# GpSimd ordering in the mode-mixing phase: staging of the per-mode weight slices and the hi/lo conversion of the spectrum

A Trainium2 kernel in raw Bass, reviewed for correctness before it was run.

## The reference

~~~python
import numpy as np
import jax
import jax.numpy as jnp
def _softmax(x, axis=-1):
    return jax.nn.softmax(x, axis=axis)
def _gelu(x):
    return jax.nn.gelu(x, approximate=True)
def _silu(x):
    return jax.nn.silu(x)
def _sigmoid(x):
    return jax.nn.sigmoid(x)
def _layernorm(x, axis=-1, eps=1e-5):
    m = jnp.mean(x, axis=axis, keepdims=True)
    v = jnp.var(x, axis=axis, keepdims=True)
    return (x - m) / jnp.sqrt(v + eps)
def _scatter_add(tgt, idx, src, axis=0):
    return tgt.at[idx].add(src)
def _segment_sum(src, seg, n):
    return jax.ops.segment_sum(src, seg, n)
kernel_name = 'mk_conv_preact_d2_conv_nchw128_cc8285'
def setup_inputs(seed: int = 0):
    np.random.seed(seed)
    _w = jnp.asarray
    def _rec_inputs():
        import jax
        import jax.numpy as jnp
        _gk = jax.random.key(seed)
        x = 0.000266 + 1 * jax.random.normal(jax.random.fold_in(_gk, 1), (8, 128, 128, 128), jnp.float32)
        return x
    x = _rec_inputs()
    def _L0_conv_setup():
        import jax, jax.numpy as jnp
        import numpy as np
        FILTER_SIZE = 6
        LRELU_UPSAMPLE = 2
        SAMPLING_RATE = 128
        CUTOFF = 64
        HALF_WIDTH = 32
        SLOPE = 0.01
        UP = LRELU_UPSAMPLE
        NUM_TAPS = FILTER_SIZE * UP
        _pad_total = -1 + (NUM_TAPS - 1) * 2
        PAD_LO = (_pad_total + UP) // 2
        PAD_HI = _pad_total - PAD_LO
        def design_lowpass_filter(numtaps, cutoff, width, fs):
            nyq = 0.5 * fs
            wn = width / nyq
            a = 2.285 * (numtaps - 1) * np.pi * wn + 7.95
            if a > 50:
                beta = 0.1102 * (a - 8.7)
            elif a > 21:
                beta = 0.5842 * (a - 21) ** 0.4 + 0.07886 * (a - 21)
            else:
                beta = 0.0
            alpha = 0.5 * (numtaps - 1)
            m = np.arange(numtaps) - alpha
            c = cutoff / nyq
            h = c * np.sinc(c * m) * np.kaiser(numtaps, beta)
            h = h / h.sum()
            return jnp.asarray(h, dtype=jnp.float32)
        def _filtered_lrelu(x, f):
            N, C, H, W = x.shape
            xr = x.reshape(N * C, 1, H, W)
            fk = f[::-1].astype(x.dtype)
            dn = ('NCHW', 'OIHW', 'NCHW')
            g = jnp.asarray(UP, x.dtype)
            kv = (fk * g).reshape(1, 1, -1, 1)
            y = jax.lax.conv_general_dilated(xr, kv, (1, 1), ((PAD_LO, PAD_HI + UP - 1), (0, 0)), lhs_dilation=(UP, UP), dimension_numbers=dn)
            kh = (fk * g).reshape(1, 1, 1, -1)
            y = jax.lax.conv_general_dilated(y, kh, (1, 1), ((0, 0), (PAD_LO, PAD_HI + UP - 1)), dimension_numbers=dn)
            y = jnp.where(y >= 0, y, y * jnp.asarray(SLOPE, y.dtype))
            y = jax.lax.conv_general_dilated(y, fk.reshape(1, 1, -1, 1), (UP, 1), ((0, 0), (0, 0)), dimension_numbers=dn)
            y = jax.lax.conv_general_dilated(y, fk.reshape(1, 1, 1, -1), (1, UP), ((0, 0), (0, 0)), dimension_numbers=dn)
            Ho, Wo = (y.shape[-2], y.shape[-1])
            return y.reshape(N, C, Ho, Wo)
        key = jax.random.key(seed)
        x = jax.random.normal(key, (8, 128, 128, 128), dtype=jnp.float32)
        f = design_lowpass_filter(NUM_TAPS, CUTOFF, HALF_WIDTH * 2, SAMPLING_RATE * UP)
        return {'x': x, 'f': f}
    _L0_conv_all = _L0_conv_setup()
    _L0_conv_in = {k: v for k, v in _L0_conv_all.items() if k in ('f', )}
    del _L0_conv_all
    def _L1_conv_setup():
        import jax, jax.numpy as jnp
        import numpy as np
        MODES1 = 64
        MODES2 = 64
        def _c(t):
            return jax.lax.complex(t[..., 0], t[..., 1])
        def _contract_tt(xf, a, b, c, d):
            ac = _c(a)[0]
            bc = _c(b)
            cc = _c(c)
            dc = _c(d)[..., 0]
            o1 = jnp.einsum('jxk,ky,bcxy->jbcxy', cc, dc, xf)
            return jnp.einsum('oi,icj,jbcxy->boxy', ac, bc, o1)
        key = jax.random.key(seed)
        ks = jax.random.split(key, 9)
        std = 0.02
        inp = {'x': jax.random.normal(ks[0], (4, 128, 256, 256), dtype=jnp.float32), 'a1': std * jax.random.normal(ks[1], (1, 128, 64, 2), dtype=jnp.float32), 'b1': std * jax.random.normal(ks[2], (64, 128, 32, 2), dtype=jnp.float32), 'c1': std * jax.random.normal(ks[3], (32, 64, 32, 2), dtype=jnp.float32), 'd1': std * jax.random.normal(ks[4], (32, 64, 1, 2), dtype=jnp.float32), 'a2': std * jax.random.normal(ks[5], (1, 128, 64, 2), dtype=jnp.float32), 'b2': std * jax.random.normal(ks[6], (64, 128, 32, 2), dtype=jnp.float32), 'c2': std * jax.random.normal(ks[7], (32, 64, 32, 2), dtype=jnp.float32), 'd2': std * jax.random.normal(ks[8], (32, 64, 1, 2), dtype=jnp.float32)}
        return inp
    _L1_conv_all = _L1_conv_setup()
    _L1_conv_in = {k: v for k, v in _L1_conv_all.items() if k in ('a1', 'b1', 'c1', 'd1', 'a2', 'b2', 'c2', 'd2', )}
    del _L1_conv_all
    return {
        "x": x,
        "L0_conv_f": _L0_conv_in["f"],
        "L1_conv_a1": _L1_conv_in["a1"],
        "L1_conv_b1": _L1_conv_in["b1"],
        "L1_conv_c1": _L1_conv_in["c1"],
        "L1_conv_d1": _L1_conv_in["d1"],
        "L1_conv_a2": _L1_conv_in["a2"],
        "L1_conv_b2": _L1_conv_in["b2"],
        "L1_conv_c2": _L1_conv_in["c2"],
        "L1_conv_d2": _L1_conv_in["d2"],
    }
def reference(x, L0_conv_f, L1_conv_a1, L1_conv_b1, L1_conv_c1, L1_conv_d1, L1_conv_a2, L1_conv_b2, L1_conv_c2, L1_conv_d2):
    import jax
    import jax.numpy as jnp
    def _L0_conv_ref(x, f):
        import jax, jax.numpy as jnp
        import numpy as np
        FILTER_SIZE = 6
        LRELU_UPSAMPLE = 2
        SAMPLING_RATE = 128
        CUTOFF = 64
        HALF_WIDTH = 32
        SLOPE = 0.01
        UP = LRELU_UPSAMPLE
        NUM_TAPS = FILTER_SIZE * UP
        _pad_total = -1 + (NUM_TAPS - 1) * 2
        PAD_LO = (_pad_total + UP) // 2
        PAD_HI = _pad_total - PAD_LO
        def design_lowpass_filter(numtaps, cutoff, width, fs):
            nyq = 0.5 * fs
            wn = width / nyq
            a = 2.285 * (numtaps - 1) * np.pi * wn + 7.95
            if a > 50:
                beta = 0.1102 * (a - 8.7)
            elif a > 21:
                beta = 0.5842 * (a - 21) ** 0.4 + 0.07886 * (a - 21)
            else:
                beta = 0.0
            alpha = 0.5 * (numtaps - 1)
            m = np.arange(numtaps) - alpha
            c = cutoff / nyq
            h = c * np.sinc(c * m) * np.kaiser(numtaps, beta)
            h = h / h.sum()
            return jnp.asarray(h, dtype=jnp.float32)
        def _filtered_lrelu(x, f):
            N, C, H, W = x.shape
            xr = x.reshape(N * C, 1, H, W)
            fk = f[::-1].astype(x.dtype)
            dn = ('NCHW', 'OIHW', 'NCHW')
            g = jnp.asarray(UP, x.dtype)
            kv = (fk * g).reshape(1, 1, -1, 1)
            y = jax.lax.conv_general_dilated(xr, kv, (1, 1), ((PAD_LO, PAD_HI + UP - 1), (0, 0)), lhs_dilation=(UP, UP), dimension_numbers=dn)
            kh = (fk * g).reshape(1, 1, 1, -1)
            y = jax.lax.conv_general_dilated(y, kh, (1, 1), ((0, 0), (PAD_LO, PAD_HI + UP - 1)), dimension_numbers=dn)
            y = jnp.where(y >= 0, y, y * jnp.asarray(SLOPE, y.dtype))
            y = jax.lax.conv_general_dilated(y, fk.reshape(1, 1, -1, 1), (UP, 1), ((0, 0), (0, 0)), dimension_numbers=dn)
            y = jax.lax.conv_general_dilated(y, fk.reshape(1, 1, 1, -1), (1, UP), ((0, 0), (0, 0)), dimension_numbers=dn)
            Ho, Wo = (y.shape[-2], y.shape[-1])
            return y.reshape(N, C, Ho, Wo)
        return _filtered_lrelu(x, f)
    def _L1_conv_ref(x, a1, b1, c1, d1, a2, b2, c2, d2):
        import jax, jax.numpy as jnp
        import numpy as np
        MODES1 = 64
        MODES2 = 64
        def _c(t):
            return jax.lax.complex(t[..., 0], t[..., 1])
        def _contract_tt(xf, a, b, c, d):
            ac = _c(a)[0]
            bc = _c(b)
            cc = _c(c)
            dc = _c(d)[..., 0]
            o1 = jnp.einsum('jxk,ky,bcxy->jbcxy', cc, dc, xf)
            return jnp.einsum('oi,icj,jbcxy->boxy', ac, bc, o1)
        B, Cin, H, W = x.shape
        Cout = a1.shape[1]
        x_ft = jnp.fft.rfft2(x)
        out1 = _contract_tt(x_ft[:, :, :MODES1, :MODES2], a1, b1, c1, d1)
        out2 = _contract_tt(x_ft[:, :, -MODES1:, :MODES2], a2, b2, c2, d2)
        out_ft = jnp.zeros((B, Cout, H, W // 2 + 1), dtype=x_ft.dtype)
        out_ft = out_ft.at[:, :, :MODES1, :MODES2].set(out1)
        out_ft = out_ft.at[:, :, -MODES1:, :MODES2].set(out2)
        return jnp.fft.irfft2(out_ft, s=(H, W))
    def _gn(v, G=32, eps=1e-5):
        B_, C_, H_, W_ = v.shape
        g = v.reshape(B_, G, C_ // G, H_, W_)
        m = jnp.mean(g, axis=(2, 3, 4), keepdims=True)
        s = jnp.var(g, axis=(2, 3, 4), keepdims=True)
        return ((g - m) / jnp.sqrt(s + eps)).reshape(v.shape)
    def _ln_c(v, eps=1e-6):
        m = jnp.mean(v, axis=1, keepdims=True)
        s = jnp.var(v, axis=1, keepdims=True)
        return (v - m) / jnp.sqrt(s + eps)
    def _ln_t(v, eps=1e-5):
        m = jnp.mean(v, axis=-1, keepdims=True)
        s = jnp.var(v, axis=-1, keepdims=True)
        return (v - m) / jnp.sqrt(s + eps)
    def _to_tokens(v):
        B_, C_, H_, W_ = v.shape
        return v.reshape(B_, C_, H_ * W_).transpose(0, 2, 1)
    def _from_tokens(t, like):
        B_, C_, H_, W_ = like.shape
        return t.transpose(0, 2, 1).reshape(B_, C_, H_, W_)
    x = x + _L0_conv_ref(_gn(x), L0_conv_f)
    x = x + _L1_conv_ref(_gn(x), L1_conv_a1, L1_conv_b1, L1_conv_c1, L1_conv_d1, L1_conv_a2, L1_conv_b2, L1_conv_c2, L1_conv_d2)
    return x
_drawn_inputs = setup_inputs
def setup_inputs(seed=0):
    import zlib
    import numpy as np
    out = dict(_drawn_inputs(seed))
    spreads = {}
    factors = {'L1_conv_a1': 8.0,
     'L1_conv_b1': 8.0,
     'L1_conv_c1': 8.0,
     'L1_conv_d1': 8.0,
     'L1_conv_a2': 8.0,
     'L1_conv_b2': 8.0,
     'L1_conv_c2': 8.0,
     'L1_conv_d2': 8.0}
    for name, (base, spread) in spreads.items():
        noise = np.random.default_rng([zlib.crc32(name.encode()), seed]).standard_normal(out[name].shape)
        drawn = base * np.exp(spread * noise) if base else spread * noise
        out[name] = jnp.asarray(drawn.astype(out[name].dtype))
    for name, factor in factors.items():
        out[name] = (out[name] * factor).astype(out[name].dtype)
    return out
~~~

## The kernel before

This version failed with a data race:

~~~text
RaceCondition: Serialization hazard (Pool instruction with Q7 core 0 reading SBUF partitions 64-79 then Pool instruction with Q7 core 4 reading SBUF partitions 64-79): the earlier instruction is Pool instruction #2060 and engine Pool is only synchronized with Pool instructions through #2059 when the current instruction issues; two Q7 cores both reading, or both writing, the same 16 SBUF partitions at the same time can corrupt data and hang the Pool engine (seen on trn2 hardware). Make the Pool engine wait for the earlier instruction's completion before it issues the current one.
Earlier instruction:
I-11858 :  PL TensorCopy out=[dt.float16@wcur_set+33152:[[512, 64], [1, 128]]] in=[dt.float16@w_st_set+1056768:[[16384, 64], [1, 128]]]  update:S[wb_cur]++1
Current instruction:
I-11861 :  PL TensorCopy out=[dt.float16@xs_set:[[4096, 128], [1, 1024]]] in=[dt.float32@xin_set:[[2048, 128], [64, 2], [128, 8], [1, 64]]]  update:S[xa_hi]++1
~~~

Parts that the change does not touch are left out, as marked.

~~~python
from contextlib import ExitStack
import concourse.bass as bass
from concourse import mybir
F32 = mybir.dt.float32
F16 = mybir.dt.float16
AX = mybir.AxisListType
ALU = mybir.AluOpType
ACT = mybir.ActivationFunctionType
B, C, H, W = 8, 128, 128, 128
TAPS = 12
UPS = 2 * H + TAPS - 2
TAIL = UPS - 2 * 128
IMGS = 4
QUADS = C // IMGS
NQ = B * QUADS
LO = 64
HI0 = (128 - TAPS + 2) // 2
TL0 = (256 - TAPS + 2) // 2
TLN = H - TL0
TR = IMGS * TAIL
MODES = 64
RANK_I, RANK_J = 64, 32
SLOPE = 0.01
EPS = 1e-5
X_SCALE = 128.0
UNITS6 = 16
HALF = 4
SLOTS = 2 * HALF
UNIT_PAIR = (0, 1, 2) * 5 + (1,)
AUX = 3
YQ = 16
APP1_AT, OUT_AT, APP0_AT = (2, 3, 4, 5), (7, 8, 9, 10), (11, 12, 14, 15)
ON_PE = bass.OrderedEngineSet([mybir.EngineType.PE])
# ... lines 34 to 39 left out
def phase1(nc, x, ut_d, dt_d, dtail_d, mask_d, dfth_d, dftw_d, ones_d, x1, spec):
    with ExitStack() as ctx:
        def sb(name, shape, dt_=F32):
            return ctx.enter_context(nc.sbuf_tensor(name, shape, dt_))
        def sem(name):
            return ctx.enter_context(nc.semaphore(name))
        ring = ctx.enter_context(nc.psum_tensor("ring1", [128, 4, 2, 512], F32))
# ... lines 47 to 59 left out
        A = sb("A", [128, 2, 2, IMGS, UPS], F16)
        At = sb("At", [128, 2, 2, IMGS, TAIL], F16)
        Y = sb("Y", [128, 2, 2, IMGS, 2, UPS], F16)
        Yb = sb("Yb", [128, 2, 2, 2, IMGS, TAIL], F16)
        L = sb("L", [128, 2, 2, UPS])
# ... lines 65 to 69 left out
        Z = sb("Z", [128, 2, 2, 2, IMGS, H], F16)
# ... lines 71 to 73 left out
        G = sb("G", [128, 128, C])
# ... lines 75 to 682 left out
def phase2(nc, spec, bn_d, bst_d, cst_d, dst_d, am_d, alt_d, fd):
    with ExitStack() as ctx:
        def sb(name, shape, dt=F32):
            return ctx.enter_context(nc.sbuf_tensor(name, shape, dt))
# ... lines 687 to 692 left out
def factors(nc, bn_d, bst_d, cst_d, dst_d, am_d, alt_d, b_hi, b_lo, w_st, am):
    CH = 32
    with ExitStack() as ctx:
        def sb(name, shape, dt=F32):
            return ctx.enter_context(nc.sbuf_tensor(name, shape, dt))
        def sem(name):
            return ctx.enter_context(nc.semaphore(name))
        ps = ctx.enter_context(nc.psum_tensor("ps_w", [128, 8, 512], F32))
        cst = sb("cst", [128, MODES, 4 * RANK_J])
        dst = sb("dst", [128, MODES])
        alt = sb("alt", [128, 1])
        wf = sb("wf", [128, 2, MODES, MODES])
        stage = sb("stage", [128, 2, CH, C])
        ext = sb("ext", [128, 6])
        top = sb("top", [128, 6])
        mag = sb("mag", [128, 2])
        inv = sb("inv", [128, 2])
        wsg = sb("wsg", [128, 1])
        back = sb("back", [128, 1])
        c_ld = sem("fc_ld")
        s_ld = [sem("fs_ld0"), sem("fs_ld1")]
        f_neg = sem("f_neg")
        f_wp = sem("f_wp")
        f_we = sem("f_we")
        f_bm = [sem("f_bm0"), sem("f_bm1")]
        f_ext = sem("f_ext")
        f_top = sem("f_top")
        k = [sem(f"f_k{n}") for n in range(6)]
        f_w = sem("f_w")
        f_sc = sem("f_sc")
        f_hi = sem("f_hi")
        f_lo = [sem("f_lo0"), sem("f_lo1")]
        consts = ((cst, cst_d), (dst, dst_d), (am, am_d), (alt, alt_d))
        chunks = [(z, c) for z in range(2) for c in range(RANK_I // CH)]
        block = ctx.enter_context(nc.Block())
        @block.sync
        def _(sp):
            for d, src in consts:
                sp.dma_start(d[:], src).then_inc(c_ld, 16)
            for z in range(2):
                sp.dma_start(stage[:, z].rearrange("p i c -> p (i c)"), bn_d[z],
                             max_dma_last_dim=4096).then_inc(s_ld[z], 16)
            for n, (z, c) in enumerate(chunks):
                e = n % 2
                if n < 2:
                    sp.wait_ge(f_bm[e], 1)
                else:
                    sp.wait_ge(f_lo[e], n // 2)
                sp.dma_start(stage[:, e], bst_d[z, :, CH * c:CH * c + CH]).then_inc(s_ld[e], 16)
        @block.tensor
        def _(pe):
            pe.wait_ge(f_neg, 1)
            for u in range(16):
                z = u // 8
                r = slice(64 * z, 64 * z + 64)
                if u >= 8:
                    pe.wait_ge(f_we, u - 7)
                for n in range(8):
                    mm = pe.matmul(ps[:, u % 8, 64 * n:64 * n + 64], cst[r, 8 * (u % 8) + n, :], dst[r, :],
                                   start=True, stop=True)
                mm.then_inc(f_wp, 1)
        @block.gpsimd
        def _(pool):
            pool.wait_ge(f_ext, 1)
            pool.partition_all_reduce(top[:], ext[:], 128, bass.bass_isa.ReduceOp.absmax).then_inc(f_top, 1)
        @block.scalar
        def _(act):
            act.wait_ge(f_sc, 1)
            for n, (z, c) in enumerate(chunks):
                e = n % 2
                act.wait_ge(s_ld[e], 16 * (n // 2 + 2))
                act.activation(b_hi[:, z, CH * c:CH * c + CH], stage[:, e], ACT.Copy, scale=inv[:, 0:1]
                               ).then_inc(f_hi, 1)
        @block.vector
        def _(dve):
            def flat(t):
                return t.rearrange("p s y -> p (s y)")
            dve.wait_ge(c_ld, 16 * len(consts))
            for t in (32, 96):
                for h in (0, 2 * RANK_J):
                    dve.tensor_scalar(cst[t:t + 32, :, h:h + RANK_J], cst[t:t + 32, :, h:h + RANK_J], -1.0, None,
                                      ALU.mult).then_inc(k[0], 1)
            dve.wait_ge(k[0], 4)
            dve.tensor_scalar(am[:, :, 0, 0:C], am[:, :, 0, 0:C], alt[:, 0:1], None, ALU.mult)
            dve.tensor_scalar(am[:, :, 1, 0:C], am[:, :, 1, 0:C], -1.0, None, ALU.mult)
            dve.tensor_scalar(am[:, :, 1, C:], am[:, :, 1, C:], alt[:, 0:1], None, ALU.mult).then_inc(f_neg, 1)
            for z in range(2):
                dve.wait_ge(s_ld[z], 16)
                v = stage[:, z].rearrange("p i c -> p (i c)")
                dve.tensor_reduce(ext[:, 2 * z:2 * z + 1], v, AX.X, ALU.max)
                dve.tensor_reduce(ext[:, 2 * z + 1:2 * z + 2], v, AX.X, ALU.min).then_inc(f_bm[z], 1)
            for u in range(16):
                dve.wait_ge(f_wp, u + 1)
                dve.tensor_copy(flat(wf[:, u // 8, 8 * (u % 8):8 * (u % 8) + 8, :]), ps[:, u % 8, :]).then_inc(f_we, 1)
            dve.wait_ge(f_we, 16)
            w_all = wf[:].rearrange("p z s y -> p (z s y)")
            dve.tensor_reduce(ext[:, 4:5], w_all, AX.X, ALU.max)
            dve.tensor_reduce(ext[:, 5:6], w_all, AX.X, ALU.min).then_inc(f_ext, 1)
            dve.wait_ge(f_top, 1)
            dve.tensor_reduce(mag[:, 0:1], top[:, 0:4], AX.X, ALU.max)
            dve.tensor_reduce(mag[:, 1:2], top[:, 4:6], AX.X, ALU.max).then_inc(k[1], 1)
            dve.wait_ge(k[1], 1)
            dve.tensor_scalar(mag[:], mag[:], 1e-30, None, ALU.max).then_inc(k[2], 1)
            dve.wait_ge(k[2], 1)
            dve.reciprocal(inv[:], mag[:]).then_inc(f_sc, 1)
            dve.tensor_scalar(back[:], mag[:, 0:1], mag[:, 1:2], X_SCALE, ALU.mult, ALU.mult).then_inc(k[4], 1)
            dve.wait_ge(f_sc, 1)
            for t in range(0, 128, 32):
                d = dve.tensor_scalar(wsg[t:t + 32, 0:1], inv[t:t + 32, 1:2], 1.0 if t % 64 == 0 else -1.0, None,
                                      ALU.mult)
            d.then_inc(k[3], 1)
            dve.wait_ge(k[4], 1)
            dve.tensor_scalar(am[:], am[:], back[:, 0:1], None, ALU.mult)
            dve.wait_ge(k[3], 1)
            dve.tensor_scalar(w_all, w_all, wsg[:, 0:1], None, ALU.mult).then_inc(k[5], 1)
            dve.wait_ge(k[5], 1)
            dve.tensor_copy(w_st[:, :, :, 0, :], wf[:]).then_inc(f_w, 1)
            dve.wait_ge(f_w, 1)
            for z in range(2):
                r = slice(64 - 64 * z, 128 - 64 * z)
                dve.tensor_tensor(w_st[r, z, :, 0, :], wf[r, z], w_st[r, z, :, 0, :], ALU.subtract).then_inc(f_w, 1)
            dve.wait_ge(f_w, 3)
            for t in (0, 64):
                dve.tensor_scalar(w_st[t:t + 32, :, :, 1, :], w_st[t + 32:t + 64, :, :, 0, :], -1.0, None, ALU.mult)
                dve.tensor_copy(w_st[t + 32:t + 64, :, :, 1, :], w_st[t:t + 32, :, :, 0, :])
            for n, (z, c) in enumerate(chunks):
                e = n % 2
                r = slice(64 * z, 64 * z + 64)
                dve.wait_ge(f_hi, n + 1)
                dve.scalar_tensor_tensor(out=b_lo[r, CH * c:CH * c + CH], in0=stage[r, e], scalar=inv[r, 0:1],
                                         in1=b_hi[r, z, CH * c:CH * c + CH], op0=ALU.mult, op1=ALU.subtract
                                         ).then_inc(f_lo[e], 1)
def modes(nc, spec, b_hi, b_lo, w_st, am, fd):
    with ExitStack() as ctx:
        def sb(name, shape, dt=F32):
            return ctx.enter_context(nc.sbuf_tensor(name, shape, dt))
        def sem(name):
            return ctx.enter_context(nc.semaphore(name))
        ring = ctx.enter_context(nc.psum_tensor("ring2", [128, 4, 2, 512], F32))
        wcur = sb("wcur", [128, 2, 2, 2 * MODES], F16)
        Mh = sb("Mh", [128, 2, MODES, 2 * RANK_I], F16)
        Ml = sb("Ml", [128, 2, MODES, 2 * RANK_I], F16)
        xin = sb("xin", [128, 2, B, 2, MODES])
        xs = sb("xs", [128, 2, 2, 2, B, MODES], F16)
        pout = sb("pout", [128, 2, 2, B, MODES])
        ft = sb("ft", [128, 2, B, 2, MODES])
        tmp = sb("tmp", [128, 2, 256])
        x_ld = [sem("xa_ld"), sem("xb_ld")]
        x_hi = [sem("xa_hi"), sem("xb_hi")]
        x_cv = [sem("xa_cv"), sem("xb_cv")]
        w_zero = sem("w_zero")
        w_cur = [sem("wa_cur"), sem("wb_cur")]
        p_bld = sem("p_bld")
        e_hi = sem("e_hi")
        e_lo = sem("e_lo")
        p_aux = sem("p_aux")
        e_tmp = sem("e_tmp")
        e_aux = sem("e_aux")
        f_st = [sem("f_st0"), sem("f_st1")]
        carried = sem("carried2")
        def first_aux(s):
            return 12 * s - 8
        def aux_groups(n):
            for first, at, kind in ((0, APP1_AT, "app1"), (4, OUT_AT, "out"), (8, APP0_AT, "app0")):
                if n in at:
                    j = at.index(n)
                    yield first + j, kind, j
        block = ctx.enter_context(nc.Block())
        @block.sync
        def _(sp):
            def load(s, z):
                sp.dma_start(xin[:, z].rearrange("p b r y -> p (b r y)"),
                             spec[bass.ds(64 * z + s, 1)].rearrange("s c b m -> (s c) (b m)")).then_inc(x_ld[z], 16)
            def store(s):
                sp.wait_ge(e_aux, first_aux(s + 1) + 8)
                for z in range(2):
                    sp.dma_start(fd[:, bass.ds(64 * z + s, 1)].rearrange("b s o m -> (s o) b m"),
                                 ft[:, z].rearrange("p b r y -> p b (r y)")).then_inc(f_st[z], 16)
            for z in range(2):
                load(0, z)
            for z in range(2):
                sp.wait_ge(x_cv[z], 1)
                load(1, z)
            with sp.Fori(1, MODES - 1) as s:
                store(s - 1)
                for z in range(2):
                    sp.wait_ge(x_cv[z], s + 1)
                    load(s + 1, z)
            for s in (MODES - 2, MODES - 1):
                store(s)
            for z in range(2):
                sp.wait_ge(f_st[z], 16 * MODES)
        @block.gpsimd
        def _(pool):
            pool.memset(wcur[:], 0.0).then_inc(w_zero, 1)
            pool.wait_ge(w_zero, 1)
            def current(s, z):
                r = slice(64 * z, 64 * z + 64)
                w = w_st[:, z, bass.ds(s, 1)].rearrange("p s v y -> p (s v y)")
                pool.tensor_copy(wcur[:, z, 0, :], w).then_inc(w_cur[z], 1)
                pool.wait_ge(w_cur[z], 2 * s + 1)
                carry(pool, carried)
                pool.tensor_copy(wcur[r, z, 1, :], w_st[r, z, bass.ds(s, 1)].rearrange("p s v y -> p (s v y)")
                                 ).then_inc(w_cur[z], 1)
            def convert(s, z):
                src = xin[:, z].rearrange("p b r y -> p r b y")
                pool.wait_ge(x_ld[z], 16 * (s + 1))
                if not isinstance(s, int):
                    pool.wait_ge(p_aux, first_aux(s) + 4 * z)
                carry(pool, carried)
                pool.tensor_copy(xs[:, z, 0], src).then_inc(x_hi[z], 1)
                pool.wait_ge(x_hi[z], s + 1)
                pool.tensor_tensor(xs[:, z, 1], src, xs[:, z, 0], ALU.subtract).then_inc(x_cv[z], 1)
                pool.wait_ge(x_cv[z], s + 1)
            for z in range(2):
                current(0, z)
            for z in range(2):
                convert(0, z)
            with pool.Fori(1, MODES) as s:
                pool.wait_ge(p_bld, 16 * s - 8)
                carry(pool, carried)
                current(s, 0)
                pool.wait_ge(p_bld, 16 * s)
                carry(pool, carried)
                current(s, 1)
                for z in range(2):
                    convert(s, z)
        @block.tensor
        def _(pe):
            def build(s, n):
                z, u = divmod(n, 8)
                if u == 0:
                    pe.wait_ge(w_cur[z], 2 * s + 2)
                if n == 15:
                    pe.wait_ge(e_lo, 16 * s + 14)
                elif n >= 3:
                    pe.wait_ge(e_lo, 16 * s + n - 2)
                elif n == 0 and not isinstance(s, int):
                    pe.wait_ge(e_lo, 16 * s - 3)
                elif n == 1:
                    wait(pe, e_lo, 16 * s)
                for k in range(8):
                    o = ring[:, UNIT_PAIR[n], k // 4, 128 * (k % 4):128 * (k % 4) + 128]
                    pe.matmul(o, b_hi[:, z, 8 * u + k, :], wcur[:, z, 0, :], start=True, stop=False)
                    mm = pe.matmul(o, b_lo[:, 8 * u + k, :], wcur[:, z, 1, :], start=False, stop=True)
                mm.then_inc(p_bld, 1)
            def apply(s, z, j, g, bank):
                if j == 0:
                    pe.wait_ge(e_lo, 16 * s + 8 * z + 8)
                    pe.wait_ge(x_cv[z], s + 1)
                wait(pe, e_aux, g - 1)
                for n in range(YQ):
                    y = YQ * j + n
                    o = ring[:, AUX, bank, 32 * n:32 * n + 32]
                    pe.matmul(o, Mh[:, z, y, :], xs[:, z, :, :, :, y].rearrange("p v r b -> p (v r b)"),
                              start=True, stop=False)
                    mm = pe.matmul(o[:, 0:16], Ml[:, z, y, :], xs[:, z, 0, :, :, y].rearrange("p r b -> p (r b)"),
                                   start=False, stop=True)
                mm.then_inc(p_aux, 1)
            def out(j, g, bank):
                pe.wait_ge(e_aux, g - 1)
                u, h = divmod(j, 2)
                for z in range(2):
                    for r in range(2):
                        mm = pe.matmul(ring[:, AUX, bank, 256 * z:256 * z + 256], am[:, z, r, C * u:C * u + C],
                                       pout[:, z, r, 4 * h:4 * h + 4, :].rearrange("p b y -> p (b y)"),
                                       start=(r == 0), stop=(r == 1))
                mm.then_inc(p_aux, 1)
            def group(s, i, kind, j):
                g = first_aux(s) + i
                if kind == "out":
                    if j == 0:
                        pe.wait_ge(e_aux, g)
                    out(j, g, i % 2)
                else:
                    z = 1 if kind == "app1" else 0
                    apply(s - z, z, j, g, i % 2)
            for n in range(16):
                build(0, n)
                for i, kind, j in aux_groups(n):
                    if kind == "app0":
                        group(0, i, kind, j)
            with nc.Fori(1, MODES, engines=ON_PE, hint_back_edge=True) as s:
                for n in range(16):
                    build(s, n)
                    for i, kind, j in aux_groups(n):
                        group(s, i, kind, j)
            for n in range(16):
                for i, kind, j in aux_groups(n):
                    if kind != "app0":
                        group(MODES, i, kind, j)
        def unit(z, u):
            return (ring[:, UNIT_PAIR[8 * z + u]].rearrange("c k (m y) -> c y (k m)", y=MODES),
                    Mh[:, z, :, 16 * u:16 * u + 16],
                    Ml[:, z, :, 16 * u:16 * u + 16])
        @block.scalar
        def _(act):
            def build(s, n):
                act.wait_ge(p_bld, 16 * s + n + 1)
                ps, hi, _lo = unit(*divmod(n, 8))
                act.activation(hi, ps, ACT.Copy).then_inc(e_hi, 1)
            def group(s, i, kind, j):
                g = first_aux(s) + i
                act.wait_ge(p_aux, g + 1)
                ps = ring[:, AUX, i % 2]
                if kind == "out":
                    act.activation(tmp[:, i % 2], ps[:, 256:512], ACT.Copy).then_inc(e_tmp, 1)
                else:
                    act.activation(tmp[:, i % 2].rearrange("p (m y) -> p m y", y=YQ),
                                   ps.rearrange("p (y m) -> p m y", y=YQ)[:, 16:32, :], ACT.Copy).then_inc(e_tmp, 1)
            for n in range(16):
                build(0, n)
                for i, kind, j in aux_groups(n):
                    if kind == "app0":
                        group(0, i, kind, j)
            with act.Fori(1, MODES) as s:
                for n in range(16):
                    build(s, n)
                    for i, kind, j in aux_groups(n):
                        group(s, i, kind, j)
            for n in range(16):
                for i, kind, j in aux_groups(n):
                    if kind != "app0":
                        group(MODES, i, kind, j)
        @block.vector
        def _(dve):
            def build(s, n):
                dve.wait_ge(e_hi, 16 * s + n + 1)
                ps, hi, lo = unit(*divmod(n, 8))
                dve.tensor_tensor(lo, ps, hi, ALU.subtract).then_inc(e_lo, 1)
            def group(s, i, kind, j, alone=False, stored=True):
                g = first_aux(s) + i
                dve.wait_ge(e_tmp, g + 1)
                ps, t = ring[:, AUX, i % 2], tmp[:, i % 2]
                if kind != "out":
                    z = 1 if kind == "app1" else 0
                    dve.tensor_tensor(pout[:, z, :, :, YQ * j:YQ * j + YQ].rearrange("p r b y -> p (r b) y"),
                                      ps.rearrange("p (y m) -> p m y", y=YQ)[:, 0:16, :],
                                      t.rearrange("p (m y) -> p m y", y=YQ), ALU.add).then_inc(e_aux, 1)
                    return
                u, h = divmod(j, 2)
                if j == 0 and stored:
                    for z in range(2):
                        dve.wait_ge(f_st[z], 16 * (s - 1))
                a = ps[:, 0:256].rearrange("p (b y) -> p b y", y=MODES)
                t = t.rearrange("p (b y) -> p b y", y=MODES)
                f = ft[:, :, 4 * h:4 * h + 4]
                if alone:
                    dve.tensor_copy(f[:, 0, :, u, :], a)
                    dve.tensor_copy(f[:, 1, :, u, :], t).then_inc(e_aux, 1)
                else:
                    dve.tensor_tensor(f[:, 0, :, u, :], a, t, ALU.add)
                    if u == 0:
                        dve.tensor_tensor(f[:, 1, :, 1, :], a, t, ALU.subtract).then_inc(e_aux, 1)
                    else:
                        dve.tensor_tensor(f[:, 1, :, 0, :], t, a, ALU.subtract).then_inc(e_aux, 1)
            def iteration(s, alone=False, stored=True):
                for n in range(16):
                    build(s, n)
                    for i, kind, j in aux_groups(n):
                        group(s, i, kind, j, alone, stored)
            for n in range(16):
                build(0, n)
                for i, kind, j in aux_groups(n):
                    if kind == "app0":
                        group(0, i, kind, j)
            iteration(1, alone=True, stored=False)
            with dve.Fori(2, MODES) as s:
                iteration(s)
            for n in range(16):
                for i, kind, j in aux_groups(n):
                    if kind != "app0":
                        group(MODES, i, kind, j)
def phase3(nc, fd, x1, iy_d, ix_d, out):
    with ExitStack() as ctx:
        def sb(name, shape):
            return ctx.enter_context(nc.sbuf_tensor(name, shape, F32))
        def sem(name):
            return ctx.enter_context(nc.semaphore(name))
        ring = ctx.enter_context(nc.psum_tensor("ring3", [128, 8, 512], F32))
        iy = sb("iy", [128, W])
        ix = sb("ix", [128, H])
        F = sb("F", [128, 2, C, 2 * MODES])
        zb = sb("zb", [128, 2, IMGS * H])
        xq = sb("xq", [128, 4, HALF * IMGS, W])
        c_ld = sem("c_ld3")
        f_ld = [sem("f_ld0"), sem("f_ld1")]
        r_ld = sem("r_ld")
        p_z = sem("p_z")
        e_z = sem("e_z")
        p_o = sem("p_o")
        e_o = sem("e_o")
        o_st = [sem("o_st0"), sem("o_st1")]
        fd_v = fd.rearrange("b s o m -> b s (o m)")
        out_v = out.rearrange("b c h w -> h (b c) w")
        block = ctx.enter_context(nc.Block())
        @block.sync
        def _(sp):
            sp.dma_start(iy[:], iy_d).then_inc(c_ld, 16)
            sp.dma_start(ix[:], ix_d).then_inc(c_ld, 16)
            def load_f(b, e):
                sp.dma_start(F[:, e].rearrange("p o m -> p (o m)"),
                             fd_v[bass.ds(b, 1)].rearrange("b p m -> (b p) m"),
                             max_dma_last_dim=16384).then_inc(f_ld[e], 16)
            def load_x(h, e):
# ... lines 1098 to 1176 left out
def program(nc, x, ut, dt, dtail, mask, dfth, dftw, ones, bn, bst, cst, dst, am, alt, iy, ix, out):
    x1 = nc.dram_tensor("x1", (H, B * C, W), F32, kind="Internal").ap()
    spec = nc.dram_tensor("spec", (128, C, B, 2 * MODES), F32, kind="Internal").ap()
    fd = nc.dram_tensor("fd", (B, 128, C, 2 * MODES), F32, kind="Internal").ap()
# ... lines 1181 to 1183 left out
def layouts(inputs):
# ... lines 1185 to 1222 left out
    return {
# ... lines 1224 to 1228 left out
        "alt": np.tile(np.array([[1.0], [-1.0]], np.float32), (64, 1)), "iy": f32(iy), "ix": f32(dfth.T),
    }
def kernel(**inputs):
# ... lines 1232 to 1236 left out
    for name, a in layouts(inputs).items():
        arrays[f"in_{name}"] = a
        args.append(nc.dram_tensor(f"in_{name}", a.shape, _mybir.dt.from_np(a.dtype), kind="ExternalInput").ap())
    args.append(nc.dram_tensor("out_0", (B, C, H, W), F32, kind="ExternalOutput").ap())
# ... lines 1241 to 1243 left out
~~~

## The change

For each Fourier mode, GpSimd stages the current weight slice into `wcur` (full rows for the high product, one half for the low correction) and splits the loaded spectrum into fp16 high and low parts. The half-partition copy for the second frequency block starts at partition 64, so its work is divided over the Q7 cores differently from the 128-partition copies around it. The change makes GpSimd wait for that copy's own completion count before its next instruction, so that no two cores read the same 16 partitions at once.

~~~diff
--- before.py
+++ after.py
@@ -893,8 +893,9 @@
                 pool.wait_ge(w_cur[z], 2 * s + 1)
                 carry(pool, carried)
                 pool.tensor_copy(wcur[r, z, 1, :], w_st[r, z, bass.ds(s, 1)].rearrange("p s v y -> p (s v y)")
                                  ).then_inc(w_cur[z], 1)
+                pool.wait_ge(w_cur[z], 2 * s + 2)
             def convert(s, z):
                 src = xin[:, z].rearrange("p b r y -> p r b y")
                 pool.wait_ge(x_ld[z], 16 * (s + 1))
                 if not isinstance(s, int):
~~~

## The check

The check is the build for the chip, then a run in the instruction-level simulator with its race detector on. The run must end, and the outputs must be finite and agree with the reference within bounds. The ways it can end:

A. it passes
B. a data race: two accesses to the same memory (SBUF, PSUM or DRAM) that nothing orders, a PSUM bank conflict among them
C. a semaphore race: a wait that different increments can meet, or an increment or clear that is not ordered with a wait and can change what the wait sees
D. deadlock or hang: instructions wait on each other for ever, whether the build finds the cycle, the simulator stops, or the run times out
E. NaN or inf turns up in an output or on the way
F. wrong values: finite, but they differ from the reference by more than the check allows
G. a read of memory that was never written or still holds another tile's data, or an access out of bounds
H. the build refuses the kernel: no space, an operand or instruction that the hardware rules do not allow, or a check of the builder such as low-precision accumulation
I. the chip stops the program with an error

## The review, before the run

**Reported hazard.** The earlier instruction is the copy `wcur[r, z, 1, :]` with `z=1, s=0`. Its output offset 33152 equals 64·512+384. The later one is the first copy of `convert(0, 0)`. The tool message puts core 0 on partitions 64-79 in the first and core 4 in the second. The Trainium skill's GPSIMD reference says consecutive Pool instructions are no barrier between cores and that a completion wait is needed.

**Count of the new wait.** `w_cur[z]` is incremented only by Pool, twice per `current(s, z)`.
- Before trip s it holds 2s. The first copy makes it 2s+1, which is waited for before the half copy. The half copy makes it 2s+2.
- `pool.wait_ge(w_cur[z], 2 * s + 2)` therefore needs exactly the half copy. No other increment can meet it.
- PE waits on the same value, and the semaphore is never cleared in the phase.
- The wait depends on Pool's own issued work alone, so it adds no cross-engine cycle.

**Remaining Pool pairs in `modes`.**
- memset, then `w_zero`.
- Full copy, then 2s+1. Half copy, then 2s+2.
- fp16 copy, then `x_hi` ≥ s+1. Subtract, then `x_cv` ≥ s+1.
- Across the back edge, the last `x_cv[1]` wait covers the next `current`.

Every Pool data instruction now waits for the one before it, both in the peeled s=0 part and in trips 1..63.

**Form of the wait.** `carry` is not shown. Three stacked waits before a `carry` already occur at `convert(s, 1)` (`x_cv[0]`, `x_ld[1]`, `p_aux`), so the new stacking at `convert(s, 0)` is not a new form. A plain wait directly before a copy also exists, after `w_zero`.

**wcur against PE.** The rewrite waits for `p_bld` ≥ 16s-8 for z=0 and 16s for z=1. Those are the last builds of trip s-1 that read each half. The zeros in the other half come from the memset and are never overwritten.

**xin and xs.** `load(s+1)` follows `x_cv[z]` ≥ s+1, so one DMA per semaphore is in flight. `convert(s, z)` waits for `p_aux` ≥ 12s-8+4z, which is the end of app0(s-1) or app1(s-1).

**Build banks.** Pair 0 at n=0 was last used at n=12, count 16s-3. Pair 1 at n=1 was last used at n=15, count 16s. Pair 2 at n=2 is covered by that same wait. n=15 needs n=13, count 16s+14. All match the code. DVE reads a pair only after ACT's `e_hi`, so the two do not collide on a bank.

**Aux banks.** Group g reuses the bank of g-2, and `wait(pe, e_aux, g - 1)` covers it. DVE follows ACT through `e_tmp`. `first_aux` is even, so `i % 2` matches g.

**Mh/Ml and pout.** Rewrites come after ACT and DVE have consumed the groups that read them: the apply groups for Mh/Ml, the `out` groups for `pout`. `out` with j=0 waits for `e_aux` ≥ g, so all of `pout` is complete.

**ft.** `store(s)` needs `e_aux` ≥ 12s+12. DVE waits for `f_st` ≥ 16(s-1) before overwriting, and s-1 stores were issued by then.

**Progress.** `store(s-1)` in SP trip s needs app1(s-1), whose load was issued two SP trips earlier, or before the loop for s=1 and s=2. There is no cycle.

**Accumulation.** Each start/stop pair is closed before the next `start=True` in the same bank. The Trainium skill's PSUM page says the start clears bits, not data, so finished columns survive. All 512 columns are written before a read.

**Numerics.** Only an ordering wait changes. The hi/lo fp16 products keep three of four terms, the dropped lo·lo term is tiny, and magnitudes are normalised with `inv` and `back`.

**Least trusted.** The earlier run stopped at s=0 of this phase, so later trips and `phase3`, part of which is not shown, were not proven by that run. A Pool instruction there with an unusual start partition and no wait between it and its neighbours could give the same kind of report. The visible semaphores of `phase3` suggest PE and evacuation engines only.

A 0.81, B 0.08, C 0.01, D 0.02, E 0.01, F 0.04, G 0.01, H 0.01, I 0.01

Forecast: A

## The result

The version passed the check. It also gave the right result on a Trainium2 chip.

## Why

The failed run and this one differ by one line in `current(s, z)`: `pool.wait_ge(w_cur[z], 2 * s + 2)`. With it the reported hazard is gone and the values are right, so the change decides the result.

**The reported pair.** The earlier instruction writes `wcur_set+33152`. One row of `wcur` is 512 elements, and 33152 = 64·512 + 256 + 128. That is partition 64, `z=1`, slot 1, so it is the half copy of `current`. Its input offset is 1056768 = 64·16384 + 8192, which is `z=1`, `s=0` of `w_st`. The later instruction writes `xs` at offset 0 and updates `xa_hi`, so it is the first copy of `convert(0, 0)`.

Before the change, only `pool.wait_ge(x_ld[z], 16 * (s + 1))` and `carry(pool, carried)` stood between the two. The first counts a DMA on `x_ld[0]`; the body of `carry` is not printed. The tool found Pool synchronized through #2059 only, one instruction short.

**Why both instructions were on Pool and still raced.** The tool message has core 0 reading partitions 64-79 for the copy that starts at 64, and core 4 reading the same partitions for the full-width copy. The Trainium skill's GPSIMD reference says a core may start the next instruction while others still work on the previous one, and gives a completion wait as the cure where one core reads what another wrote; the tool message asks for the same wait here.

**The new count.** Only Pool increments `w_cur[z]`, twice per call. Before call s it stands at 2s; the full copy makes it 2s+1 and the half copy 2s+2. The wait can be met by the half copy alone.

At `s=0`, `z=1` it asks for 2. At `s=63`, the last trip of `pool.Fori(1, MODES)`, it asks for 128, which is 64 calls times two. PE's `pe.wait_ge(w_cur[z], 2 * s + 2)` uses the same count, so its meaning is unchanged.

**The loop trips.** In a loop trip the instruction after the `z=1` half copy is again `convert(s, 0)`. Its `p_aux` wait for 12s−8 is met by `app0` of the trip before, which does not depend on the current half copy. By the printed waits the hazard therefore stood in all 63 loop trips too, though the failed run stopped before them. The line sits inside `current`, so it serves the peeled part and the loop alike.

**The other Pool pairs.** Memset to copy is closed by `w_zero`, full copy to half copy by `2 * s + 1`, hi copy to subtract by `x_hi`, and subtract to the next instruction by `x_cv`.

**No deadlock.** The wait needs only an instruction Pool has already issued. That copy has no wait on a later Pool instruction.

**Small slips that would break it (not run).**
- A wait for `2 * s + 1` after the half copy is already met and orders nothing.
- A wait for `2 * s + 3` is one more than the call produces, and Pool would stop there.
- A wait added only before the peeled `convert(0, 0)` would leave the loop trips open.

**Not settled.** No run has the wait for `z=1` alone, so it is not shown that the `z=0` half copy needs it. That copy starts at partition 0, and the earlier report did not name it. What `carry` contributes is not shown either.

## On a chip

A simulator pass leaves open timing between Q7 cores that the race detector does not model; here the kernel also gave the right result on a Trainium2 chip, which is one result and no bound on rare interleavings. That this kind of overlap matters on silicon rests on the tool message ("seen on trn2 hardware"); the GPSIMD reference's measured stale reads between cores are a neighbouring case, a read after another core's write.

## The review in hindsight

The forecast was right. The deciding step was the count: "Before trip s it holds 2s. The first copy makes it 2s+1, which is waited for before the half copy. The half copy makes it 2s+2." Together with the list of Pool pairs and the step across the back edge, it closed every place in `modes` where the same report could come back.

The review also decoded the offset 33152 instead of guessing which copy was meant, and so tied the report to the half copy with `z=1`. Its `s=0` follows from the input offset, which the review did not decode.

Two points were left thin. It did not say why the loop's own waits would not cover the hazard: `p_aux` at 12s−8 is met by the previous trip's `app0`, independent of the half copy. It also did not ask why the `z=0` half copy went unreported, though its start at partition 0 gives a likely reason. Neither affected the forecast.

Its doubt about later trips and `phase3` was fair, since the failed run had stopped early.

## What to carry to other kernels

On GpSimd, treat each instruction as unordered with the next unless a wait that proves its completion (on its own count, or on work that had itself waited for it), an explicit drain or a draining barrier stands between them, above all when the two start at different partitions; reads against reads count as well where different Q7 cores read the same 16 partitions. When such a wait is added, count the semaphore so that only the intended instruction can reach the value, in the peeled part, in the last trip and over the back edge. Then list the other pairs of instructions on that engine, neighbours first, because a report like the one here names a single pair.
